# Edge-typed graph message-passing layer with normalization, ReLU and node-type update

A Trainium2 kernel in raw Bass, and a series of changes to it. Each change is traced through the code, then its result is given.

The kernel first normalizes node rows, transposes them on PE, and writes a table of three typed messages per node; PE, ACT and DVE share this phase through PSUM banks `psT`, `psH` and `psE`. Edges are then summed on two paths: groups of 512 gathered rows go through one-hot matmuls into `psS` and `ring_s`, while later edges become count matrices in `psB`. DVE cuts those counts into digits, and PE multiplies them with bf16 planes of the table in `psQ`, after which DVE adds the sums into `ring_d`. A step loop runs on PE, ACT and DVE, and finished node blocks are multiplied with the node weights and added to the residual rows. Counting semaphores such as `d_build`, `d_count`, `grp_mm`, `acc_add`, `turn_a` and `turn_d` order the engines.

## The inputs

The reference program's inputs, by name, type and shape:

~~~text
x: float32 [6250, 128]
src: int32 [206250]
dst: int32 [206250]
edge_type_3: int32 [206250]
node_type_3: int32 [6250]
L0_gnn_W_e: float32 [3, 128, 128]
L0_gnn_b_e: float32 [3, 128]
L0_gnn_W_n: float32 [3, 128, 512]
L0_gnn_b_n: float32 [3, 128]
~~~

## The kernel

This version passes the check below. Parts that the changes do not touch are left out, as marked.

~~~python
import concourse.bass as bass
from concourse import mybir
from contextlib import ExitStack
F32 = mybir.dt.float32
I32 = mybir.dt.int32
BF16 = mybir.dt.bfloat16
F16 = mybir.dt.float16
I16 = mybir.dt.int16
ALU = mybir.AluOpType
ACT = mybir.ActivationFunctionType
AX_X = mybir.AxisListType.X
P = 128
T = 3
EPS = 1e-5
TPG = 4
GE = TPG * P
UN = 4
HN = 8
MN = 8
CHUNKS = (8, 24)
XB = 4
DEVIATE = (6, 23)
FAR = 1 << 20
PAD_SRC = 2666666
PAD_TYPE = -T * PAD_SRC
BATCHES = 26
BW = 2
WT = 15
WE = WT * P
LEAD = 12
SLOTS = 5
OFF = (0, 3, 9, 11)
WID = (8, 8, 7, 9)
WS = 9
MID = 9
WG = 20
D_OFF = (0, 4, 9, 13, 17, 21, 25, 29, 33, 36, 40, 44, 47, 51, 55)
D_WID = (9, 9, 7, 7, 7, 7, 6, 6, 6, 8, 8, 7, 9, 9, 9)
D_WS = 9
D_MID = 27
D_AT = (0, 7, 12)
ROUND = 12582912.0
SL = 64
CUT = (0, 10, 20, 29, 39, 47, 56, 64)
UNITS = ((0, 1), (2, 3), (4, 5, 6))
OWN = ((0, 1, 2, 3), (5, 6, 7, 8), (10, 11, 12, 13, 14))
CROSS = (4, 9)
BG = BW * len(UNITS)
HALF = 64
LEFT = 16
HB = 49
HOTS = 3
WIDE = 8
WAKE = 10
MC = 7
SLOPE = 15.5
SLACK = 64
AHEAD = 72
UNIT = 2.0 ** 24
LANE = (1.0, 16.0, 256.0)
FIELD = (0x00F, 0x0F0, 0x700)
DIGS = 4
RING_S = 6
RING_D = 6
def build(nc, x, src, dst, etype, ntype, w_e, b_e, w_n, b_n, out):
    N, D = x.shape
    E = src.shape[0]
    NB = -(-N // P)
    NF = N // P
    NR = N - NF * P
    NR16 = NR // 16 * 16
    G = -(-E // GE)
    GF = E // GE
    ER = E - GF * GE
    TD = T * D
    NW = BATCHES * BW
    E0 = E - NW * WE
    LR = LEAD + NW
    GD = -(-E0 // GE)
    NS = GD
    SF = E0 // GE
    SR = E0 - SF * GE
    PIECES = len(CUT) - 1
    NQ = T * BATCHES
    NP = D // P + T
    PW = 3 * D + 2
    BP = T * MC
    SB_ = 2
    GB = SB_ + 1
    ES = SB_ * GE
    WC = (WT + 1) // 2
    EW = ES + WC * P
    JT = HB * D_WS
    COUNT = (P, GD - P)
# ... lines 95 to 99 left out
    table = nc.dram_tensor("message_table", [NB * P, TD], F32, kind="Internal").ap()
    table_rows = table.rearrange("n (t d) -> (n t) d", t=T)
    own_hT = nc.dram_tensor("own_hT", [NB, D, P], F32, kind="Internal").ap()
    D0, D1 = 1, NS - 7
    def group_at(s):
        return NS - 1 - s
    DENSE = [("build", k) for k in range(BG)]
# ... lines 107 to 111 left out
    SPLIT = (-1, -1, -1, 0, 0, 1, 1, 2, 2, 3, 3, 4, 4, 5, 5, 6, 6, 7, 7, 8, 8)
    def splits_at(s):
        return [m for m in range(BP) if SPLIT[m] == s]
    EARLY = BG
    SIZE = {"prod": 3, "finish": 9}
    BUILD_SIZE = (2, 2, 3)
    def size(piece):
        kind, i = piece
        return BUILD_SIZE[i % 3] if kind == "build" else SIZE[kind]
    def dealt(finishing):
        steps = range(D0, D1 + 1)
        left = sum(size(piece) for piece in DENSE[EARLY:]) + SIZE["finish"] * sum(finishing.count(s) for s in steps)
        hand, at = {}, EARLY
        for s in steps:
            done = SIZE["finish"] * finishing.count(s)
            room = left / (D1 + 1 - s) - done
            z = at
            while (z < len(DENSE) and (room >= size(DENSE[z]) / 2 or s == D1)
                   and not (DENSE[z][0] == "prod" and DENSE[z][1] < BP and s < SPLIT[DENSE[z][1]] + 2)):
                room -= size(DENSE[z])
                z += 1
            hand[s], left, at = DENSE[at:z], left - done - sum(size(piece) for piece in DENSE[at:z]), z
        return hand
    def reach_s(g):
        return (SLOPE * g - SLACK - MID) // P, (SLOPE * g + AHEAD + WG - 1) // P
    def reach_d(w):
        first = SLOPE / TPG * (E0 // P + w * WT)
        return (first - SLACK - D_MID) // P, (first + AHEAD + SL - 1) // P
    def touches(g, i):
        return reach_s(g)[0] <= i <= reach_s(g)[1]
    def wide_touches(w, i):
        return reach_d(w)[0] <= i <= reach_d(w)[1]
    def plan(hand):
        at = {i: s for s in range(D0, D1 + 1) for kind, i in hand[s] if kind == "prod"}
        last = [at[q * MC + MC - 1] for q in range(NQ)]
# ... lines 147 to 156 left out
    HAND = dealt([])
    for _ in range(6):
        HAND = dealt([f + 1 for f in plan(HAND)[4]])
    PROD_STEP, LAST, READY, ORDER, FIN = plan(HAND)
    def pieces(s):
        return HAND.get(s, [])
    LATE = [j for j in range(NB) if FIN[j] > LAST[NQ - 2] + 2]
    SECOND = LATE[1::2]
    def bank_last(j):
        return max([k for k in range(j) if (k in SECOND) == (j in SECOND)], default=None)
    STEPS = FIN[-1] + 3
    BLOCK_AT = {i: FIN[j] for j, i in enumerate(ORDER)}
    def gone(i, s):
        return i < 0 or i >= NB or BLOCK_AT[i] <= s - 2
    def finished(s):
        return len([f for f in FIN if f <= s - 2])
    def ring_bases():
        base, at, moves, top = int(reach_s(group_at(0))[1]) - RING_S + 1, {}, {}, int(reach_s(group_at(0))[1])
        for s in range(NS):
            low, high = (max(int(v), 0) for v in reach_s(group_at(s)))
            while gone(top, s) and top > high:
                top -= 1
            if low < base:
                new = top - RING_S + 1
                assert new <= low and new < base, (s, low, top, base)
                moves[s] = (base, new, [(i - base, i - new) for i in range(top, base - 1, -1)], (0, base - new))
                base = new
            assert high < base + RING_S
            at[s] = base
        return at, moves
# ... lines 187 to 201 left out
    BASE_S, MOVES_S = ring_bases()
    BASE_D, MOVES_D = wide_bases()
    MOVED_AT = sorted([(s, "s", s) for s in MOVES_S] + [(LAST[b * T] + 2, "d", b) for b in MOVES_D])
    ADD_S, ADD_D, THROUGH, MOVED = [], [], [], {}
# ... lines 206 to 221 left out
    def places(j):
# ... lines 223 to 226 left out
        if any(wide_touches(w, i) for w in range(NW)):
            out.append(("d", i - BASE_D[max(b for b in range(BATCHES) if b == 0 or LAST[b * T] + 2 <= step)]))
        return out, max([wait] + [MOVED[m] for m in moved])
    def sums_of(s):
        return [q for q in range(NQ) if LAST[q] + 1 == s]
    def turns_of(s):
        return [q for q in range(NQ) if LAST[q] + 1 == s]
    def adds_of(s):
        return [q for q in range(NQ) if LAST[q] + 2 == s]
    def fin_at(s):
        return [j for j in range(NB) if FIN[j] == s]
    SWITCH = min(p for p in range(NQ * MC) if PROD_STEP[p] >= SPLIT[-1] + 3)
    def slot_of(p):
        return p % 2 if p < SWITCH else p % DIGS
    SLOT_USER = [max([o for o in range(max(p - 2 * DIGS, 0), p) if slot_of(o) == slot_of(p)], default=None)
                 for p in range(NQ * MC)]
    LEFT_OVER, COMING = {}, {}
# ... lines 244 to 254 left out
    CHECK = LAST[NQ - 1] + 2
    with ExitStack() as ctx:
        def sb(name, shape, dt=F32):
            return ctx.enter_context(nc.sbuf_tensor(name, shape, dt))
        def sem(name):
            return ctx.enter_context(nc.semaphore(name))
        ring_s = sb("ring_s", [P, T, LEFT + RING_S * P])
        ring_d = sb("ring_d", [P, T, RING_D * P])
        ring = {"s": ring_s[:, :, LEFT:], "d": ring_d[:, :, :]}
        mem = sb("mem", [P, T * NB * PW // 2])
        planes = mem[:, :].bitcast(BF16).rearrange("p (t h w) -> p t h w", t=T, h=NB)
        raw = mem[:, :].rearrange("p (t h w) -> p t h w", t=T, h=NB)[:, :, :, D // 2:D // 2 + D]
        def chunk(m):
            return m // MC, slice(m % MC * MC, (m % MC + 1) * MC)
        flat = mem[:, 0:T * NB * P]
        nodes = flat.rearrange("p (t n) -> p t n", t=T)
        rows = sb("rows", [P, SLOTS, TPG, D])
        def prep(a, k):
            return a[:, k * EW:(k + 1) * EW]
        def near(a):
            return a[:, 0:ES].rearrange("p (b j) -> p b j", b=SB_)
        def far(a):
            return a[:, ES:EW]
        FW = EW - ES
        SPARE_AT = EW + 4 * FW
        EDGES_AT = SPARE_AT + 7 * TD + 8 * P
# ... lines 281 to 289 left out
        AB = HB * BW * SL
        KEPT = [u for own in OWN for u in own]
        JW = HB * sum(D_WID[u] for u in KEPT)
        JAT = {u: HB * sum(D_WID[v] for v in KEPT if v < u) for u in KEPT}
        JB = max(AB, NB * D)
# ... lines 295 to 357 left out
        def msg_at(i):
            s = i % MN
            return msg[:, s, :] if s < UN else more[:, (s - UN) * TD:(s - UN + 1) * TD]
# ... lines 361 to 372 left out
        ps = [ctx.enter_context(nc.psum_tensor(f"ps{i}", [P, 512], F32)) for i in range(8)]
        psT = ps[0:2]
        psH = [ps[2], ps[3], ps[6], ps[7]]
        psE = ps[4:6]
        psS = ps[0]
        psI = ps[1]
        psB = ps[2:5]
        psQ = ps[5:7]
        psF = ps[7]
        def sums_bank(j):
            return psQ[(NQ - 2) % 2] if j in SECOND else psF
        edges_in = sem("edges_in")
        x_in = [sem(f"x_in{i}") for i in range(3)]
        we_in = sem("we_in")
        wn_in = sem("wn_in")
        bias_in = sem("bias_in")
# ... lines 389 to 469 left out
        ROWS_OUT = [16 * len(range(s, NB, MN)) for s in range(MN)]
        SETS = "AAAAAADDDADAADADA"
        IDX, LOW, KEY, PAIR, OK, TYP = 4, 6, 7, 9, 15, 16
        TURN_AT = (22, 24, 26, 28, 30, 32, 34, 36, 41, 42, 43, 44, 45, 46, 47)
        SHARED = 35
        ZEROED = [(one, t, a) for one in (ring_s, ring_d) for t in range(T) for a in range(0, one.shape[2], GE)]
        EDGE_LOADS = 3 * 6 + 4
        G16 = (SF - P) // 16 * 16
        CUTS = (0,) + CHUNKS + (NB,)
        X_PARTS = -(-(NF - CHUNKS[1]) // XB)
        def blk(i):
            return slice(i * D, (i + 1) * D)
        def act_has(i):
            return i % 2 == 0 or i < SHARED
        def wide_keys(to, m):
            n = 2 * TPG
            b = (m - PAIR) // 3
            return (to[:, :, b * n:(b + 1) * n].rearrange("p w (c h) -> p c h w", h=2),
                    psE[m % 2][:, :].rearrange("p (c h w) -> p c h w", h=2, w=HALF)[:, :, :, LEAD:LR])
        def bank_of(i, p):
            return i // 3 * PIECES + p
        def set_sem(m):
            e = SETS[m]
            return turn_a if e == "A" else turn_d, SETS[:m + 1].count(e)
# ... lines 494 to 496 left out
            def load_x_rows(a, b, c):
                sp.dma_start(xb[:, a * D:b * D],
                             x[a * P:b * P, :].rearrange("(b p) d -> p b d", p=P)).then_inc(x_in[c], 16)
            arrays = ((e_src, src), (e_typ, etype), (e_dst, dst))
            def first_groups(to, e0):
                sp.dma_start(near(to)[0:P, 0, :], e0[0:P * GE]
                             .rearrange("(r j) -> r j", j=GE)).then_inc(edges_in, 16)
            def more_groups(to, e0):
                sp.dma_start(near(to)[0:G16, 1, :], e0[P * GE:(P + G16) * GE]
                             .rearrange("(r j) -> r j", j=GE)).then_inc(edges_in, 16)
            def last_groups(to, e0):
                sp.dma_start(near(to)[G16:SF - P, 1, :], e0[(P + G16) * GE:SF * GE]
                             .rearrange("(r j) -> r j", j=GE)).then_inc(edges_in, 16)
                sp.dma_start(near(to)[SF - P:GD - P, 1, 0:SR], e0[SF * GE:E0]
                             .rearrange("(r j) -> r j", r=1)).then_inc(edges_in, 16)
            def dense_tiles(e0):
                return e0[E0 - LEAD * WE:E].rearrange("(w u j) -> w u j", u=WT, j=P)
            def dense_rows(to, e0):
                here = far(to).rearrange("p (c j) -> p c j", j=P)
                for h in range(2):
                    sp.dma_start(here[h * HALF:h * HALF + LR, 0:WC - h, :],
                                 dense_tiles(e0)[:, h:WT:2, :]).then_inc(edges_in, 16)
# ... lines 519 to 550 left out
            def load_planes(m):
                if m >= MC:
                    sp.wait_ge(m_top, m - MC + 1)
                t, at = chunk(m)
                sp.dma_start(raw[:, t, at, :], table[at.start * P:at.stop * P, t * D:(t + 1) * D]
                             .rearrange("(h p) d -> p h d", p=P)).then_inc(m_in[m % MC], 16)
# ... lines 557 to 563 left out
            def store(j):
                i = ORDER[j]
                sp.wait_ge(fin_ok, j + 1)
                n = min(P, N - i * P)
                sp.dma_start(out[i * P:i * P + n, :], xr[0:n, j % 4, :]).then_inc(o_st[j % 4], 16)
# ... lines 569 to 638 left out
        def _(pe):
            n = [0]
            def weight(a):
                if n[0] >= 2:
                    pe.wait_ge(w_c, n[0] - 1)
                pe.transpose(psT[n[0] % 2][:, 0:P], a, ident[:, :]).then_inc(w_t, 1)
                n[0] += 1
# ... lines 646 to 652 left out
            def tr(i):
                pe.wait_ge(h_ok, i + 1)
                pe.transpose(psT[i % 2][:, 0:P], h[:, i % UN, :], ident[:, :]).then_inc(h_t, 1)
            def mm(i):
# ... lines 657 to 659 left out
                if i == 0:
                    pe.wait_ge(hT_ok, 1)
                    pe.matmul(psH[s][:, 0:TD], hT[:, i % HN, :], weT[:, :], start=True, stop=False)
                    pe.wait_ge(bias_ok, 1)
                    pe.matmul(psH[s][:, 0:TD], ones[:, :], be_all[:, :], start=False, stop=True).then_inc(tab_mm, 1)
                    return
                pe.matmul(psH[s][:, 0:TD], ones[:, :], be_all[:, :], start=True, stop=False)
                pe.wait_ge(hT_ok, i + 1)
                pe.matmul(psH[s][:, 0:TD], hT[:, i % HN, :], weT[:, :], start=False, stop=True).then_inc(tab_mm, 1)
            def turn(m, n, cols):
                if m >= 2:
                    pe.wait_ge(*set_sem(m - 2))
                for u in range(n):
                    t = pe.transpose(psE[m % 2][:, u * P:(u + 1) * P], cols(u), ident[:, :])
                t.then_inc(turn_t, 1)
            def row(m, n, col):
                pe.wait_ge(*set_sem(m - 2))
                for b in range(n):
                    t = pe.matmul(psE[m % 2][0:1, b * P:(b + 1) * P], col(b), ident[:, :], start=True, stop=True)
                t.then_inc(turn_t, 1)
            def part(u):
                return slice(u * P, (u + 1) * P)
            pe.wait_ge(w_c, n[0])
            tr(0)
            for i in range(NB):
# ... lines 685 to 687 left out
                if i in TURN_AT:
# ... lines 689 to 704 left out
                    else:
# ... lines 706 to 708 left out
                        turn(m, TPG, lambda u: e_jlo[:, a, part(TPG * b + u)])
            pe.wait_ge(ok_all, 1)
            row(OK, 1, lambda b: all_ok[:, 0:1])
            pe.wait_ge(types_ok, 1)
            turn(TYP, 1, lambda t: nt_f)
            for k in range(UN):
                pe.wait_ge(tab_msg[k], len(range(k, NB, UN)))
            pe.wait_ge(*set_sem(OK))
            pe.wait_ge(*set_sem(TYP))
            def gathered(s):
                pe.wait_ge(landed[s % SLOTS], 16 * TPG * (s // SLOTS + 1))
                pe.wait_ge(hot_ok, s + 1)
                if s >= 1:
                    pe.wait_ge(acc_add, ADD_S[s - 1])
                to = psS[:, 0:T * WG].rearrange("p (t w) -> p t w", t=T)
                for u in range(TPG):
                    m = pe.matmul(to[:, :, OFF[u]:OFF[u] + WS], rows[:, s % SLOTS, u, :],
                                  onehot[:, s % 4, u, :].rearrange("p (t w) -> p t w", t=T),
                                  start=(u == 0), stop=(u == TPG - 1), skip_group_check=True)
                m.then_inc(grp_mm, 1)
            def hots(i, u):
                if u in CROSS:
                    return lmid[u][:, 0, :], jmid[u][:, 0, :]
                return lhot[:, KEPT.index(u), :], jhot[:, JAT[u]:JAT[u] + HB * D_WID[u]]
            def count(i):
                pe.wait_ge(dhot_ok, i + 1)
                for p in UNITS[i % 3]:
                    m = bank_of(i, p)
                    if m >= 3:
                        pe.wait_ge(d_count, m - 2)
                    low, high = CUT[p], CUT[p + 1]
                    tiles = [u for u in range(WT) if D_OFF[u] < high and D_OFF[u] + D_WID[u] > low]
                    for u in tiles:
                        a, z = max(D_OFF[u], low), min(D_OFF[u] + D_WID[u], high)
                        rows_hot, cols_hot = hots(i, u)
                        t = pe.matmul(psB[m % 3][:, HB * (a - low):HB * (z - low)], rows_hot,
                                      cols_hot[:, HB * (a - D_OFF[u]):HB * (z - D_OFF[u])],
                                      start=(u == tiles[0]), stop=(u == tiles[-1]), skip_group_check=True)
                    t.then_inc(d_build, 1)
            def product(i):
                q, c = divmod(i, MC)
                t = q % T
                if c == 0 and q >= 2:
                    pe.wait_ge(acc_add, ADD_D[q - 2])
                if i < BP:
                    pe.wait_ge(m_low, i + 1)
                pe.wait_ge(dig_ok, i + 1)
                for e in range(MC):
                    m = pe.matmul(psQ[q % 2][0:BW * SL, 0:3 * D + 1], dig_f[:, slot_of(i), e, :],
                                  planes[:, t, c * MC + e, 0:3 * D + 1], start=(c + e == 0),
                                  stop=(c == MC - 1 and e == MC - 1))
                m.then_inc(d_prod, 1)
            def turn_slots(q):
                pe.wait_ge(d_sum, q + 1)
                pe.transpose(psQ[q % 2][:, 3 * D:3 * D + BW * SL], slots[:, q % 2, :],
                             ident[0:BW * SL, 0:BW * SL]).then_inc(d_turn, 1)
            def finish(j):
                pe.wait_ge(hT_ld[j % 4], 16 * (j // 4 + 1))
                to = sums_bank(j)
                if bank_last(j) is not None:
                    pe.wait_ge(fin_ok, bank_last(j) + 1)
                if j in SECOND:
                    pe.wait_ge(acc_add, ADD_D[NQ - 2])
                pe.matmul(to[:, 0:TD], ones[:, :], bn_all[:, :], start=True, stop=False)
                pe.matmul(to[:, 0:TD], hT_own[:, j % 4, :], wnT[:, 0, :], start=False, stop=False)
                held, count = places(j)
                pe.wait_ge(acc_add, count)
                for k, (kind, at) in enumerate(held):
                    for t in range(T):
                        m = pe.matmul(to[:, 0:TD], ring[kind][:, t, at * P:(at + 1) * P], wnT[:, 1 + t, :],
                                      start=False, stop=(k == len(held) - 1 and t == T - 1))
                m.then_inc(fin_mm, 1)
            for kind, i in DENSE[0:EARLY]:
                count(i)
            for s in range(STEPS):
                if s < NS:
                    gathered(s)
                for j in fin_at(s - 1):
                    finish(j)
                for kind, i in pieces(s)[:2]:
                    if kind == "build":
                        count(i)
                    else:
                        product(i)
                for q in turns_of(s):
                    turn_slots(q)
                for kind, i in pieces(s)[2:]:
                    if kind == "build":
                        count(i)
                    else:
                        product(i)
                if s == CHECK + 1:
                    pe.wait_ge(d_count, BATCHES * BW * PIECES)
                    pe.wait_ge(seen_in, 1)
                    pe.matmul(psB[0][0:1, 0:P], seen_all[:, 0:1], ident[:, :], start=True, stop=True).then_inc(seen_t, 1)
            pe.wait_ge(ctl_ok, 1)
            rest = pe.value_load(flag[0:1, 0:1], min_val=0, max_val=1)
# ... lines 806 to 828 left out
        def _(act):
# ... lines 830 to 836 left out
            def weight(o, a):
                act.wait_ge(w_t, n[0] + 1)
                act.copy(o, psT[n[0] % 2][:, 0:a]).then_inc(w_c, 1)
                n[0] += 1
            def deviations(c):
                a, b = CUTS[c], CUTS[c + 1]
                act.wait_ge(var_ok, c + 1)
                act.activation(std[:, a:b], mv[:, a:b, 1], ACT.Sqrt, bias=eps[:, 0:1]).then_inc(std_ok, 1)
            def norm(i):
                act.activation(h[:, i % UN, :], xb[:, blk(i)], ACT.Relu, scale=rstd[:, i:i + 1],
                               bias=nbias[:, i:i + 1]).then_inc(h_ok, 1)
            def copy_t(i):
                act.wait_ge(h_t, i + 1)
                if i >= HN:
                    act.wait_ge(tab_mm, i - HN + 1)
                    act.wait_ge(hT_out[i % HN], 16 * (i // HN))
                act.copy(hT[:, i % HN, :], psT[i % 2][:, 0:P]).then_inc(hT_ok, 1)
            def relu(i):
                act.wait_ge(tab_mm, i + 1)
                if i >= MN:
                    act.wait_ge(tab_out[i % MN], 16 * (i // MN))
                act.activation(msg_at(i), psH[i % UN][:, 0:TD], ACT.Relu).then_inc(tab_msg[i % UN], 1)
            def take(m):
                act.wait_ge(turn_t, m + 1)
                if m < IDX:
                    act.copy(wnT[:, m, :], psE[m % 2][:, 0:TD]).then_inc(turn_a, 1)
                    return
                if m < LOW:
# ... lines 865 to 867 left out
                    return
                act.copy(*wide_keys(wkey if (m - PAIR) % 3 else jkey, m)).then_inc(turn_a, 1)
            act.wait_ge(zeroed, 2)
            act.activation(warm[:, :], eps[:, 0:1], ACT.Sqrt, bias=zero[:, 0:1])
# ... lines 872 to 888 left out
            relu(NB - 1)
            act.wait_ge(turn_t, TYP + 1)
            act.copy(ntT[:, :], psE[TYP % 2][:, 0:NB]).then_inc(turn_a, 1)
            def counted(i):
                q, k = divmod(i, BG)
                if k == 0 and q >= 2:
                    act.wait_ge(dig_ok, (q - 1) * BP)
                for p in UNITS[i % 3]:
                    m, n = bank_of(i, p), CUT[p + 1] - CUT[p]
                    a = k // 3 * SL + CUT[p]
                    act.wait_ge(d_build, m + 1)
                    act.copy(counts[q % 2][:, :, a:a + n],
                             psB[m % 3][:, 0:HB * n].rearrange("p (w h) -> p h w", w=n)).then_inc(d_count, 1)
            def plane_top(m):
                t, at = chunk(m)
                act.wait_ge(m_in[m % MC], 16 * (m // MC + 1))
                act.copy(planes[:, t, at, 0:D], raw[:, t, at, :]).then_inc(m_top, 1)
            def plane_mid(m):
                t, at = chunk(m)
                act.wait_ge(m_rest, m + 1)
                act.copy(planes[:, t, at, D:2 * D], rest_of[m % 2]).then_inc(m_mid, 1)
            for i in range(3):
                counted(i)
# ... lines 912 to 919 left out
            plane_mid(2)
            act.wait_ge(turn_d, SETS[:OK + 1].count("D"))
            for s in range(STEPS):
                if s > 0:
# ... lines 924 to 932 left out
            with act.If(rest > 0):
                act.wait_ge(d_prod, NQ * MC)
                for a in range(4):
                    act.wait_ge(o_st[a], 16 * len(range(a, NB, 4)))
                edges = (src, etype, dst)
                with act.Fori(0, GF) as r:
# ... lines 939 to 966 left out
        def _(dve):
            c = [0]
            def link(ins):
                c[0] += 1
                ins.then_inc(dv, 1)
                dve.wait_ge(dv, c[0])
# ... lines 973 to 988 left out
            dve.wait_ge(consts, 2)
            dve.tensor_scalar(ident[:, :], iota_p, iota_c[:, 0:1], None, ALU.is_equal).then_inc(ident_ok, 1)
            for k in range(2):
                link(dve.tensor_scalar(pick[:, k:k + 1], iota_c[0:3, 0:1], float(k + 1), -1.0, ALU.is_ge, ALU.mult))
# ... lines 993 to 1004 left out
            def sums(i):
                dve.bn_stats(stats[:, i % 4, :], xb[:, blk(i)]).then_inc(stat, 1)
            def moments(i):
                dve.wait_ge(stat, i + 1)
                return dve.bn_aggr(mv[:, i, :], stats[:, i % 4, :])
# ... lines 1010 to 1017 left out
            def inverses(k):
                a, b = CUTS[k], CUTS[k + 1]
                dve.wait_ge(std_ok, k + 1)
                link(dve.reciprocal(rstd[:, a:b], std[:, a:b]))
                dve.scalar_tensor_tensor(out=nbias[:, a:b], in0=mv[:, a:b, 0], scalar=-1.0, in1=rstd[:, a:b],
                                         op0=ALU.mult, op1=ALU.mult).then_inc(norm_ok, 1)
            def relu(i):
                dve.wait_ge(tab_mm, i + 1)
                if i >= MN:
                    dve.wait_ge(tab_out[i % MN], 16 * (i // MN))
                dve.tensor_scalar(msg_at(i), psH[i % UN][:, 0:TD], 0.0, None, ALU.max).then_inc(tab_msg[i % UN], 1)
# ... lines 1029 to 1036 left out
            def parts(a, u):
                return near(a)[:, :, u * P:(u + 1) * P]
            def tile(a, u):
                return far(a)[:, u * P:(u + 1) * P]
            def level(a):
                return a[:, 0:SB_].unsqueeze(2)
# ... lines 1043 to 1072 left out
            def unsigned(a):
                return a.bitcast(mybir.dt.uint32)
# ... lines 1075 to 1084 left out
            dve.scalar_tensor_tensor(out=near(e_key), in0=near(e_key), scalar=1.0, in1=near(e_ok),
                                     op0=ALU.add, op1=ALU.mult).then_inc(key_ok, 1)
            dve.wait_ge(lead_ok, 2)
            link(dve.tensor_scalar(e_hi, far(e_src), 7, None, ALU.arith_shift_right))
# ... lines 1089 to 1100 left out
            def hot(s):
                if s >= 4:
                    dve.wait_ge(grp_mm, s - 3)
                dve.tensor_tensor(onehot[:, s % 4, :, :], iota_b, key[:, group_at(s), :].unsqueeze(2).to_broadcast(shape),
                                  ALU.is_equal).then_inc(hot_ok, 1)
            def dense_hot(i):
                b, k = divmod(i, BG)
                w, kind = b * BW + k // 3, k % 3
                if i >= 3:
                    o = i - 3 if kind == 2 else i - 2
                    dve.wait_ge(d_build, bank_of(o, UNITS[o % 3][-1]) + 1)
                def column_hot(to, u):
                    dve.tensor_scalar(to, iota_j[:, 0:HB * D_WID[u]], jkey[:, w, u:u + 1], wkey[:, w, u:u + 1],
                                      ALU.is_equal, ALU.mult)
                numbers = iota_l[:, :] if i < 2 else iota_n
                for u in OWN[kind]:
                    column_hot(jhot[:, JAT[u]:JAT[u] + HB * D_WID[u]], u)
                if kind < 2:
                    u = CROSS[kind]
                    column_hot(jmid[u][:, 0, :], u)
                    dve.tensor_tensor(lmid[u][:, 0, :], numbers, lkey[:, w, u:u + 1].to_broadcast([P, P]),
                                      ALU.is_equal)
                u, n = OWN[kind][0], len(OWN[kind])
                at = KEPT.index(u)
                full = [P, n, P]
                dve.tensor_tensor(lhot[:, at:at + n, :], numbers.unsqueeze(1).to_broadcast(full),
                                  lkey[:, w, u:u + n].unsqueeze(2).to_broadcast(full),
                                  ALU.is_equal).then_inc(dhot_ok, 1)
            def taken(m, to, n):
                dve.wait_ge(turn_t, m + 1)
                return to.rearrange("p g u -> p u g"), psE[m % 2][:, :].rearrange("p (u g) -> p u g", u=TPG)[:, :, 0:n]
            def take_low():
                dve.wait_ge(turn_t, LOW + 1)
                got = psE[LOW % 2]
                for base in sorted(set(BASE_S.values())):
                    here = [group_at(s) for s in range(NS) if BASE_S[s] == base]
                    m = dve.tensor_scalar(col_s[:, min(here):max(here) + 1], got[0:1, min(here):max(here) + 1],
                                          float(LEFT - P * base), 0.0, ALU.add, ALU.max)
                wide = got[0:1, SB_ * P + LEAD:SB_ * P + LR].rearrange("p (b k) -> p b k", k=BW)
                for base in sorted(set(BASE_D.values())):
                    here = [b for b in range(BATCHES) if BASE_D[b] == base]
                    m = dve.tensor_scalar(col_d[:, min(here):max(here) + 1, 0:BW], wide[:, min(here):max(here) + 1, :],
                                          float(-P * base), 0.0, ALU.add, ALU.max)
                m.then_inc(turn_d, 1)
                dve.wait_ge(turn_d, 1)
                dve.tensor_scalar(col_s[:, 0:GD], col_s[:, 0:GD], float(LEFT + RING_S * P - WG), None, ALU.min)
                link(dve.tensor_scalar(col_d[:, :, 0:BW], col_d[:, :, 0:BW], float(RING_D * P - SL), None, ALU.min))
            def take_key(b):
                dve.tensor_copy(*taken(KEY + b, key[:, b * P:b * P + COUNT[b], :], COUNT[b])).then_inc(turn_d, 1)
            def take_low_bits(b):
                m = PAIR + 3 * b + 1
                dve.wait_ge(turn_t, m + 1)
                to, got = wide_keys(lkey, m)
                dve.tensor_scalar(to, got, 1.0, None, ALU.add).then_inc(turn_d, 1)
            relu(SHARED)
            take_low()
            take_key(0)
            relu(SHARED + 2)
            link(dve.scalar_tensor_tensor(out=e_ok, in0=e_typ, scalar=0.0, in1=e_ok, op0=ALU.is_lt, op1=ALU.max))
            relu(SHARED + 4)
            take_key(1)
            relu(SHARED + 6)
            link(dve.tensor_reduce(all_ok[:, :], e_ok, AX_X, ALU.min))
            dve.sem_inc(ok_all, 1)
            relu(SHARED + 8)
            take_low_bits(0)
            dve.wait_ge(turn_a, 1)
            own_w = wnT[:, 0, :].rearrange("p (t o) -> p t o", t=T)
            dve.tensor_tensor(own_w, own_w, ident[:, :].unsqueeze(1).to_broadcast([P, T, D]), ALU.add)
            dve.wait_ge(small_in, 32)
            dve.tensor_copy(nt_f, nt_raw).then_inc(types_ok, 1)
            relu(SHARED + 10)
            dve.wait_ge(turn_a, SETS[:PAIR + 3].count("A"))
            dve.wait_ge(turn_d, SETS[:PAIR + 2].count("D"))
            dense_hot(0)
            relu(SHARED + 12)
            take_low_bits(1)
            dve.wait_ge(turn_a, SETS[:PAIR + 6].count("A"))
            dve.wait_ge(turn_d, SETS[:PAIR + 5].count("D"))
            dense_hot(1)
            assert SHARED + 12 == NB - 2
            dve.wait_ge(turn_t, OK + 1)
            link(dve.tensor_reduce(rest_row[:, :], psE[OK % 2][0:1, 0:P], AX_X, ALU.min))
            dve.sem_inc(turn_d, 1)
            cols = [dve.alloc_register(f"col{k}") for k in range(4)]
            dense_cols = [dve.alloc_register(f"dense_col{k}") for k in range(4)]
            def at_col(reg, width, most):
                return bass.ds(dve.snap(reg, min_val=0, max_val=most), width)
            def add_to(there, sums_, count):
                if count > 1:
                    dve.wait_ge(acc_add, count - 1)
                dve.tensor_tensor(there, sums_, there, ALU.add).then_inc(acc_add, 1)
            def add_scaled(there, sums_, scale, count):
                if count > 1:
                    dve.wait_ge(acc_add, count - 1)
                dve.scalar_tensor_tensor(out=there, in0=sums_, scalar=scale, in1=there,
                                         op0=ALU.mult, op1=ALU.add).then_inc(acc_add, 1)
            def shift(one, move, step, count):
                steps_, (a, n) = move[2], move[3]
                dve.wait_ge(fin_mm, finished(step))
                for k, (was, now) in enumerate(steps_):
                    dve.wait_ge(acc_add, count - len(steps_) - 1 + k)
                    dve.tensor_copy(one[:, :, now * P:(now + 1) * P], one[:, :, was * P:(was + 1) * P]).then_inc(acc_add, 1)
                dve.wait_ge(acc_add, count - 1)
                dve.memset(one[:, :, a * P:(a + n) * P], 0.0).then_inc(acc_add, 1)
            def add(s):
                g = group_at(s)
                if s == 0 or g % 4 == 3:
                    dve.load(cols, col_s[0:1, g - g % 4:g - g % 4 + 4])
                dve.wait_ge(grp_mm, s + 1)
                add_to(ring_s[:, :, at_col(cols[g % 4], WG, LEFT + RING_S * P - WG)], psS[:, 0:T * WG].rearrange("p (t w) -> p t w", t=T), ADD_S[s])
            def dense_add(q):
                b, t = divmod(q, T)
                if t == 0:
                    if b in MOVES_D:
                        shift(ring["d"], MOVES_D[b], LAST[q] + 2, MOVED["d", b])
                    dve.load(dense_cols, col_d[0:1, b, :])
                dve.wait_ge(d_turn, q + 1)
                for k in range(BW):
                    add_scaled(ring_d[:, t, at_col(dense_cols[k], SL, RING_D * P - SL)],
                               psQ[q % 2][:, 3 * D + k * SL:3 * D + (k + 1) * SL], UNIT / LANE[t], ADD_D[q] - BW + k + 1)
            def digits(p):
                q, c = divmod(p, MC)
                b, t = divmod(q, T)
                if p % BP == 0:
                    dve.wait_ge(d_count, BW * PIECES * (b + 1))
                if SLOT_USER[p] is not None:
                    dve.wait_ge(d_prod, SLOT_USER[p] + 1)
                if p == SWITCH:
                    dve.wait_ge(m_low, BP)
                dve.tensor_scalar(dig[:, slot_of(p), :, :], counts[b % 2][:, c * MC:(c + 1) * MC, :], FIELD[t], None,
                                  ALU.bitwise_and).then_inc(dig_ok, 1)
            def all_seen():
                dve.wait_ge(d_sum, NQ)
                link(dve.tensor_reduce(seen_all[:, :], seen[:, :], AX_X, ALU.add))
                dve.sem_inc(seen_in, 1)
            def judge():
                dve.wait_ge(seen_t, 1)
                link(dve.tensor_reduce(seen_ok[:, 0:1], psB[0][0:1, 0:P], AX_X, ALU.add))
                link(dve.scalar_tensor_tensor(out=seen_ok[:, 1:2], in0=seen_ok[:, 0:1], scalar=float(NW * WE),
                                              in1=rest_row[:, :], op0=ALU.is_equal, op1=ALU.mult))
                dve.tensor_scalar(flag[:, 0:1], seen_ok[:, 1:2], -1.0, 1.0, ALU.mult, ALU.add).then_inc(ctl_ok, 1)
            def dense_sum(q):
                dve.wait_ge(d_prod, (q + 1) * MC)
                if q >= 2:
                    dve.wait_ge(d_turn, q - 1)
                dve.tensor_scalar(seen[:, q:q + 1], psQ[q % 2][0:BW * SL, 3 * D:3 * D + 1], UNIT / LANE[q % T], None, ALU.mult)
                dve.tensor_reduce(slots[:, q % 2, :], psQ[q % 2][0:BW * SL, 0:3 * D].rearrange("p (v d) -> p d v", v=3),
                                  AX_X, ALU.add).then_inc(d_sum, 1)
            def plane_rest(m):
                t, at = chunk(m)
                dve.wait_ge(m_top, m + 1)
                if m >= 2:
                    dve.wait_ge(m_low, m - 1)
                dve.tensor_tensor(rest_of[m % 2], raw[:, t, at, :], planes[:, t, at, 0:D], ALU.subtract).then_inc(m_rest, 1)
            def plane_low(m):
                t, at = chunk(m)
                dve.wait_ge(m_mid, m + 1)
                dve.tensor_tensor(planes[:, t, at, 2 * D:3 * D], rest_of[m % 2], planes[:, t, at, D:2 * D],
                                  ALU.subtract).then_inc(m_low, 1)
            def finish(j):
                i = ORDER[j]
                dve.wait_ge(x_ld[j % 4], 16 * (j // 4 + 1))
                dve.wait_ge(fin_mm, j + 1)
                for t in range(T):
                    if t:
                        dve.wait_ge(fin_part, (T - 1) * j + t)
                    dve.scalar_tensor_tensor(out=xr[:, j % 4, :], in0=sums_bank(j)[:, t * D:(t + 1) * D], scalar=mask[:, t, i:i + 1],
                                             in1=xr[:, j % 4, :], op0=ALU.mult, op1=ALU.add).then_inc(
                                                 fin_part if t < T - 1 else fin_ok, 1)
            assert (NB - 2) % 2 == 1 and T * WS <= P
            dve.wait_ge(hT_ok, NB - 1)
            link(dve.tensor_copy(iota_n, iota_l[:, :]))
            dense_hot(2)
            hot(0)
            dense_hot(3)
            plane_rest(0)
            dve.memset(planes[:, :, :, 3 * D:PW], 1.0)
            dense_hot(4)
            plane_rest(1)
            plane_low(0)
            dense_hot(5)
            plane_rest(2)
            plane_low(1)
            plane_low(2)
            dve.wait_ge(turn_a, SETS.count("A"))
            for t in range(T):
                m = dve.tensor_scalar(mask[:, t, :], ntT[:, :], float(t), None, ALU.is_equal)
            link(m)
            dve.wait_ge(acc_zero, len(ZEROED))
            for s in range(STEPS):
                if s in MOVES_S:
                    shift(ring["s"], MOVES_S[s], s, MOVED["s", s])
                if s + 1 < NS:
                    hot(s + 1)
                for q in adds_of(s):
                    dense_add(q)
                for p in LEFT_OVER[s]:
                    digits(p)
                for q in sums_of(s):
                    dense_sum(q)
                coming = [i for kind, i in pieces(s + 1) if kind == "build"]
                for i in coming[:1]:
                    dense_hot(i)
                if s < NS:
                    add(s)
                for p in COMING[s][:2]:
                    digits(p)
                for j in fin_at(s - 2):
                    finish(j)
                for m in splits_at(s - 1) if s > 0 else []:
                    plane_low(m)
                for i in coming[1:]:
                    dense_hot(i)
                for m in splits_at(s):
# ... lines 1316 to 1324 left out
            with dve.If(rest > 0):
# ... lines 1326 to 1329 left out
                def rest_group(r):
# ... lines 1331 to 1339 left out
                    with dve.Fori(0, NB) as k:
# ... lines 1341 to 1346 left out
                        dve.tensor_tensor(there, psS[:, 0:TD].rearrange("p (n t) -> p t n", t=T), there,
                                          ALU.add).then_inc(fb_add, 1)
                        dve.wait_ge(fb_add, r * NB + (k + 1))
                        dve.tensor_copy(fb_key[0], fb_key[1])
# ... lines 1351 to 1362 left out
                with dve.Fori(0, NB) as i:
                    dve.wait_ge(fb_h, i + 1)
                    dve.wait_ge(fb_fin, i + 1)
                    for t in range(T):
                        if t:
                            dve.wait_ge(fb_part, i * (T - 1) + t)
                        dve.scalar_tensor_tensor(out=xr[:, 0, :], in0=psF[:, t * D:(t + 1) * D],
                                                 scalar=mask[:, t, bass.ds(i, 1)], in1=xr[:, 0, :],
                                                 op0=ALU.mult, op1=ALU.add).then_inc(fb_part if t < T - 1 else fb_row, 1)
_INS = ["x", "src", "dst", "edge_type_3", "node_type_3", "L0_gnn_W_e", "L0_gnn_b_e", "L0_gnn_W_n", "L0_gnn_b_n"]
def kernel(**inputs):
    import numpy as _np
    import concourse.bacc as _bacc
    from concourse import mybir as _mybir
    from concourse.bass_utils import run_bass_kernel_spmd as _run
    nc = _bacc.Bacc("TRN2", target_bir_lowering=False, num_devices=1, dynamic_dma_scratch_size=4096)
    arrays, args = {}, []
    for name in _INS:
        a = _np.ascontiguousarray(inputs[name])
        arrays[f"in_{name}_dram"] = a
        args.append(nc.dram_tensor(f"in_{name}_dram", a.shape, _mybir.dt.from_np(a.dtype), kind="ExternalInput").ap())
    shape = _np.shape(inputs["x"])
    out = nc.dram_tensor("out_dram", shape, _mybir.dt.float32, kind="ExternalOutput").ap()
# ... lines 1386 to 1389 left out
~~~

## The check

Each version is built for the chip and then run in the instruction-level simulator with its race detector on. The run must end, and the outputs must be finite and agree with the reference within bounds. A version can fail by a data race (a PSUM bank conflict among them), a semaphore race, a deadlock, NaN or inf, wrong values, a read of memory that it has not written, or a refusal by the build. The simulator fills memory that was never written with NaN and refuses most reads of bytes that still belong to an earlier tile.

## Change 1, to the kernel above

~~~diff
--- before.py
+++ after.py
@@ -1152,24 +1152,26 @@
                 dve.wait_ge(turn_t, m + 1)
                 to, got = wide_keys(lkey, m)
                 dve.tensor_scalar(to, got, 1.0, None, ALU.add).then_inc(turn_d, 1)
-            relu(SHARED)
+            link(dve.scalar_tensor_tensor(out=e_ok, in0=e_typ, scalar=0.0, in1=e_ok, op0=ALU.is_lt, op1=ALU.max))
+            link(dve.tensor_reduce(all_ok[:, :], e_ok, AX_X, ALU.min))
+            dve.sem_inc(ok_all, 1)
+            for i in range(SHARED, TURN_AT[KEY], 2):
+                relu(i)
             take_low()
             take_key(0)
-            relu(SHARED + 2)
-            link(dve.scalar_tensor_tensor(out=e_ok, in0=e_typ, scalar=0.0, in1=e_ok, op0=ALU.is_lt, op1=ALU.max))
-            relu(SHARED + 4)
+            relu(37)
             take_key(1)
-            relu(SHARED + 6)
-            link(dve.tensor_reduce(all_ok[:, :], e_ok, AX_X, ALU.min))
-            dve.sem_inc(ok_all, 1)
-            relu(SHARED + 8)
+            relu(39)
             take_low_bits(0)
+            relu(41)
             dve.wait_ge(turn_a, 1)
             own_w = wnT[:, 0, :].rearrange("p (t o) -> p t o", t=T)
             dve.tensor_tensor(own_w, own_w, ident[:, :].unsqueeze(1).to_broadcast([P, T, D]), ALU.add)
             dve.wait_ge(small_in, 32)
             dve.tensor_copy(nt_f, nt_raw).then_inc(types_ok, 1)
-            relu(SHARED + 10)
+            relu(43)
+            take_low_bits(1)
+            relu(45)
             dve.wait_ge(turn_a, SETS[:PAIR + 3].count("A"))
             dve.wait_ge(turn_d, SETS[:PAIR + 2].count("D"))
             dense_hot(0)
~~~

The change moves the final `e_ok` update, the `all_ok` reduction and `ok_all` ahead of `relu(SHARED)`, and rearranges the later `relu` and `take_*` calls, adding `take_low_bits(1)` before `relu(45)`. Two things are to be checked: whether `e_ok` and `e_typ` are final and free of other users when the update runs, and whether `turn_d` rises once per "D" turn in `SETS`, guarding each `psE` bank's reuse.

The moved update and reduction now cross only `relu`, `take_low` and `take_key`, whose operands are `msg_at`, `col_s`, `col_d`, `key`, `psH` and `psE`. Both moved instructions keep `link`, so the reduction waits for the update and `ok_all` follows it. PE still waits for `ok_all` behind its loop over `NB`. Nothing printed breaks this place.

`SETS` has "D" at 6, 7, 8, 10, 13 and 15, so `row(OK, ...)` starts once `turn_d` is 5, which should mean that turn 13 has left `psE[1]`. `take_low`, two `take_key` calls and `take_low_bits(0)` give 4, and the added `take_low_bits(1)` gives 5. The old `take_low_bits(1)` after `relu(SHARED + 12)` remains, so turn 13 is read twice.

After the first read PE may write `psE[1]`, which is `ps[5]`, on partition 0. The second read waits only for `turn_t` of 14, already reached, and covers all partitions. Nothing orders the two; the Trainium skill's PSUM page calls that a bank collision. The extra read also lifts `turn_d` to 6 too early, but only on its own completion, after the collision.

Verdict: it fails with a data race.

Result: the version failed with a data race.

~~~text
PsumBankConflict: PSUM bank conflict (core 0): DVE READ(ps5) and the earlier PE WRITE(ps5) both use PSUM bank 5, partitions 0-31, and nothing orders them: the earlier instruction is PE instruction #216 and engine DVE is only synchronized with PE instructions through #209. Two engines may not access one 2048-byte PSUM bank within the same 32-partition quadrant at the same time, reads included and whether or not their bytes overlap (here partitions 0-0 on PE and 0-127 on DVE): the bank is one single-ported RAM per partition and the hardware does not arbitrate. On trn2 the NEFF runs to completion and NRT reports TRAINIUM_NC_ERROR_TYPE_PSUM_COLLISION (NRT_EXEC_COMPLETED_WITH_ERR, code 1004), a colliding read can return corrupted data and a colliding Activation or DVE write is mostly dropped; measured for every pairing of a PE write, an Activation read or write and a DVE read or write in one block, clean across quadrants and across banks. Order the two with a semaphore wait, or put them on different banks. (neuron-cc's scheduler fences such pairs, in a pass concourse does not run; Tile serializes the accesses to each PSUM bank.)
[cut]
~~~

## Change 2, to the kernel above

This one passes the check and is taken as given; later changes start from it.

~~~diff
--- before.py
+++ after.py
@@ -734,14 +734,14 @@
                 pe.wait_ge(dhot_ok, i + 1)
                 for p in UNITS[i % 3]:
                     m = bank_of(i, p)
-                    if m >= 3:
-                        pe.wait_ge(d_count, m - 2)
+                    if m >= 2:
+                        pe.wait_ge(d_count, m - 1)
                     low, high = CUT[p], CUT[p + 1]
                     tiles = [u for u in range(WT) if D_OFF[u] < high and D_OFF[u] + D_WID[u] > low]
                     for u in tiles:
                         a, z = max(D_OFF[u], low), min(D_OFF[u] + D_WID[u], high)
                         rows_hot, cols_hot = hots(i, u)
-                        t = pe.matmul(psB[m % 3][:, HB * (a - low):HB * (z - low)], rows_hot,
+                        t = pe.matmul(psB[m % 2][:, HB * (a - low):HB * (z - low)], rows_hot,
                                       cols_hot[:, HB * (a - D_OFF[u]):HB * (z - D_OFF[u])],
                                       start=(u == tiles[0]), stop=(u == tiles[-1]), skip_group_check=True)
                     t.then_inc(d_build, 1)
@@ -898,7 +898,7 @@
                     a = k // 3 * SL + CUT[p]
                     act.wait_ge(d_build, m + 1)
                     act.copy(counts[q % 2][:, :, a:a + n],
-                             psB[m % 3][:, 0:HB * n].rearrange("p (w h) -> p h w", w=n)).then_inc(d_count, 1)
+                             psB[m % 2][:, 0:HB * n].rearrange("p (w h) -> p h w", w=n)).then_inc(d_count, 1)
             def plane_top(m):
                 t, at = chunk(m)
                 act.wait_ge(m_in[m % MC], 16 * (m // MC + 1))
~~~

## Change 3, on top of change 2

~~~diff
--- before.py
+++ after.py
@@ -376,9 +376,12 @@
         psE = ps[4:6]
         psS = ps[0]
         psI = ps[1]
-        psB = ps[2:5]
+        psB = ps[2:4]
+        psS2 = ps[4]
         psQ = ps[5:7]
         psF = ps[7]
+        def group_sums(s):
+            return (psS, psS2)[s % 2][:, 0:T * WG].rearrange("p (t w) -> p t w", t=T)
         def sums_bank(j):
             return psQ[(NQ - 2) % 2] if j in SECOND else psF
         edges_in = sem("edges_in")
@@ -718,9 +721,9 @@
             def gathered(s):
                 pe.wait_ge(landed[s % SLOTS], 16 * TPG * (s // SLOTS + 1))
                 pe.wait_ge(hot_ok, s + 1)
-                if s >= 1:
-                    pe.wait_ge(acc_add, ADD_S[s - 1])
-                to = psS[:, 0:T * WG].rearrange("p (t w) -> p t w", t=T)
+                if s >= 2:
+                    pe.wait_ge(acc_add, ADD_S[s - 2])
+                to = group_sums(s)
                 for u in range(TPG):
                     m = pe.matmul(to[:, :, OFF[u]:OFF[u] + WS], rows[:, s % SLOTS, u, :],
                                   onehot[:, s % 4, u, :].rearrange("p (t w) -> p t w", t=T),
@@ -1208,7 +1211,7 @@
                 if s == 0 or g % 4 == 3:
                     dve.load(cols, col_s[0:1, g - g % 4:g - g % 4 + 4])
                 dve.wait_ge(grp_mm, s + 1)
-                add_to(ring_s[:, :, at_col(cols[g % 4], WG, LEFT + RING_S * P - WG)], psS[:, 0:T * WG].rearrange("p (t w) -> p t w", t=T), ADD_S[s])
+                add_to(ring_s[:, :, at_col(cols[g % 4], WG, LEFT + RING_S * P - WG)], group_sums(s), ADD_S[s])
             def dense_add(q):
                 b, t = divmod(q, T)
                 if t == 0:
~~~

The change cuts `psB` to two banks, makes `ps[4]` a second group-sum bank `psS2`, and lets `gathered` wait on `ADD_S[s - 2]` in place of `ADD_S[s - 1]`. Two things are to be checked: whether all use of `ps[4]` as `psE[0]` has ended before `gathered` first writes `psS2`, and whether the `acc_add` wait covers the read by `add(s - 2)` of the bank `gathered(s)` rewrites.

`ps[4]` is `psE[0]`, which holds the even turns 0 to 16. `SETS` has eleven "A" and six "D" entries. Before the first `gathered`, PE executes `pe.wait_ge(*set_sem(OK))`, which is `turn_d` of 6, and `pe.wait_ge(*set_sem(TYP))`, which is `turn_a` of 11. Those totals include every take of all 17 turns, the last being ACT's copy into `ntT`. In the version it starts from `count` and `counted` use `psB[m % 2]`, so `ps[2]` and `ps[3]` suffice. `ps[4]` is free when `gathered(1)` first writes `psS2`.

Each increment of `acc_add` in `add_to`, `add_scaled` and `shift` comes behind a wait for the value one below it, so `ADD_S[s]` is reached exactly when `add(s)` completes. `gathered(s)` writes `(psS, psS2)[s % 2]`, last read by `add(s - 2)`, and from `s` of 2 it waits for `ADD_S[s - 2]`. In return `add(s)` waits for `grp_mm` of `s + 1` and reads `group_sums(s)`, the same bank. While `add(s - 1)` reads, PE writes the other bank, and the Trainium skill's PSUM page lets different banks run together. `onehot` has four slots, rewritten only after `grp_mm` of `s - 3`, so running one group further ahead is safe.

Verdict: it passes the check.

Result: the version passed the check.

## Change 4, on top of change 2

~~~diff
--- before.py
+++ after.py
@@ -741,7 +741,7 @@
                     for u in tiles:
                         a, z = max(D_OFF[u], low), min(D_OFF[u] + D_WID[u], high)
                         rows_hot, cols_hot = hots(i, u)
-                        t = pe.matmul(psB[m % 2][:, HB * (a - low):HB * (z - low)], rows_hot,
+                        t = pe.matmul(psB[m % 3][:, HB * (a - low):HB * (z - low)], rows_hot,
                                       cols_hot[:, HB * (a - D_OFF[u]):HB * (z - D_OFF[u])],
                                       start=(u == tiles[0]), stop=(u == tiles[-1]), skip_group_check=True)
                     t.then_inc(d_build, 1)
@@ -898,7 +898,7 @@
                     a = k // 3 * SL + CUT[p]
                     act.wait_ge(d_build, m + 1)
                     act.copy(counts[q % 2][:, :, a:a + n],
-                             psB[m % 2][:, 0:HB * n].rearrange("p (w h) -> p h w", w=n)).then_inc(d_count, 1)
+                             psB[m % 3][:, 0:HB * n].rearrange("p (w h) -> p h w", w=n)).then_inc(d_count, 1)
             def plane_top(m):
                 t, at = chunk(m)
                 act.wait_ge(m_in[m % MC], 16 * (m // MC + 1))
~~~

The change makes `count` and `counted` cycle through three banks of `psB` again, leaving the `count` wait at `d_count` of `m - 1`. Two things are to be checked: whether that wait covers the last read of `psB[m % 3]` and can always be met, and whether `psB[2]`, which is also `psE[0]`, has no other user left when `count` first writes it.

`psB` is `ps[2:5]`, and both the matmul in `count` and the copy in `counted` now name `psB[m % 3]`, so copy `m` reads the bank filled for `m`. The last read of that bank before it is rewritten is copy `m - 3`, which brings `d_count` to `m - 2`. PE waits for `m - 1`, and copies are issued and counted in piece order on ACT, so one copy more than needed is covered. The awaited copy `m - 2` needs `d_build` of `m - 1`, which pieces ahead of `m` on PE raise. The waits are those of the version it starts from; the bank index enters none of them, so they are met in the same order.

`psB[2]` is `ps[4]`, first written for piece 2 in `count(1)`. As `psE[0]` it holds the even turns 0 to 16. Ahead of every `count`, PE waits through `set_sem(OK)` for `turn_d` of 6 and through `set_sem(TYP)` for `turn_a` of 11, which are all "D" and all "A" takes in `SETS`. Turn 16, the last user, is ACT's copy into `ntT` and is the eleventh of `turn_a`. `psH` is `ps[2]`, `ps[3]`, `ps[6]` and `ps[7]`, and `psS` is `ps[0]`, so neither touches `ps[4]`.

Verdict: it passes the check.

Result: the version passed the check.
